# A change to a kernel

A Trainium2 kernel in raw Bass. Each change is traced through the code before it is run; then its result is given, and at the end why.

## The inputs

From the reference program:

~~~python
kernel_name = 'mk_xattn_ffn_d2_seqx_r4_82f186'
~~~

The reference program's inputs, by name, type and shape:

~~~text
x: float32 [4, 1024, 256]
ctx_1024: float32 [4, 77, 256]
mask_BxS2_ik0: int32 [4, 77]
L0_xattn_W_Q: float32 [256, 256]
L0_xattn_b_Q: float32 [256]
L0_xattn_W_K: float32 [256, 256]
L0_xattn_b_K: float32 [256]
L0_xattn_W_V: float32 [256, 256]
L0_xattn_b_V: float32 [256]
L0_xattn_W_O: float32 [256, 256]
L0_xattn_b_O: float32 [256]
L0_ffn_q_node_w: float32 [15, 256]
L0_ffn_q_node_b: float32 [15]
L0_ffn_q_w1: float32 [16, 256, 64]
L0_ffn_q_b1: float32 [16, 64]
L0_ffn_q_w2: float32 [16, 64, 256]
L0_ffn_q_b2: float32 [16, 256]
L0_ffn_k_node_w: float32 [15, 256]
L0_ffn_k_node_b: float32 [15]
L0_ffn_k_w1: float32 [16, 256, 64]
L0_ffn_k_b1: float32 [16, 64]
L0_ffn_k_w2: float32 [16, 64, 256]
L0_ffn_k_b2: float32 [16, 256]
L0_ffn_v_node_w: float32 [15, 256]
L0_ffn_v_node_b: float32 [15]
L0_ffn_v_w1: float32 [16, 256, 64]
L0_ffn_v_b1: float32 [16, 64]
L0_ffn_v_w2: float32 [16, 64, 256]
L0_ffn_v_b2: float32 [16, 256]
L1_xattn_q_w: float32 [256, 256]
L1_xattn_q_b: float32 [256]
L1_xattn_k_w: float32 [256, 256]
L1_xattn_k_b: float32 [256]
L1_xattn_v_w: float32 [256, 256]
L1_xattn_v_b: float32 [256]
L1_ffn_router_w: float32 [256, 8]
L1_ffn_router_b: float32 [8]
L1_ffn_w_c_fc: float32 [8, 256, 1024]
L1_ffn_b_c_fc: float32 [8, 1, 1024]
L1_ffn_w_gate: float32 [8, 256, 1024]
L1_ffn_b_gate: float32 [8, 1, 1024]
L1_ffn_w_c_proj: float32 [8, 1024, 256]
L1_ffn_b_c_proj: float32 [8, 1, 256]
~~~

## The kernel

This version passes the check below. Parts that the changes do not touch are left out, as marked.

~~~python
import concourse.bass as bass
from concourse import mybir
from contextlib import ExitStack
F32 = mybir.dt.float32
BF16 = mybir.dt.bfloat16
I32 = mybir.dt.int32
U32 = mybir.dt.uint32
ALU = mybir.AluOpType
ACT = mybir.ActivationFunctionType
AX = mybir.AxisListType
P = 128
B, SEQ, D = 4, 1024, 256
NT = B * SEQ // P
TPB = SEQ // P
GT = 4
DC = D // P
HEADS, DK, CTX = 16, 16, 77
HH = HEADS // 2
# ... lines 19 to 28 left out
SET_TILES = NT + LEAVES
SET_ROWS = SET_TILES * P
FS = 8
GB = 2
WS = 4
IT_SET = SET_TILES // FS
W1W = DC * LEAF_W + 2
ZR = 16
# ... lines 37 to 47 stand in the diff
    def __init__(self, eng, sem):
        self.eng, self.sem, self.base, self.n = eng, sem, 0, 0
    def restart(self, base):
        self.base, self.n = base, 0
    def count(self, ins):
        self.n += 1
        ins.then_inc(self.sem, 1)
    def wait(self):
        self.eng.wait_ge(self.sem, self.base + self.n)
# ... lines 57 to 59 left out
def xattn_ffn_kernel(nc, x_in, ctx_in, mask_in, xa, ffn, moe, out):
    es = ExitStack()
    with es:
        def sb(name, shape, dt=F32, scope=es):
            return scope.enter_context(nc.sbuf_tensor(name, shape, dt))
        def pb(name, shape, dt=F32, scope=es):
            return scope.enter_context(nc.psum_tensor(name, shape, dt))
        def sem(name):
            return es.enter_context(nc.semaphore(name))
        x = sb("x", [P, NT, D])
        ident = sb("ident", [P, P])
# ... lines 71 to 73 left out
        nw = sb("nw", [P, 2, NT])
        stat_all = sb("stat_all", [P, NT, 6])
        mean_all = sb("mean_all", [P, NT])
        rstd_all = sb("rstd_all", [P, NT])
# ... lines 78 to 89 left out
        zq = sb("zq", [P, NT, D])
# ... lines 91 to 94 left out
        onehot = sb("onehot", [P, NT, LEAVES3], BF16)
        before = sb("before", [P, NT + 1, LEAVES3], BF16)
# ... lines 97 to 101 left out
        expert_id = sb("expert_id", [P, EXPERTS])
        trash = sb("trash", [P, B, TOPK * TPB])
        scan_on = sb("scan_on", [P, EXPERTS, TOPK * TPB])
        cnt_i = sb("cnt_i", [P, LEAVES3], I32)
        padded, incl, base = (sb(n, [P, LEAVES3]) for n in ("padded", "incl", "base"))
        rowt = sb("rowt", [P, TPB, LEAVES3])
        rowf = sb("rowf", [P, 3, TPB])
        row_i = sb("row_i", [P, 3, NT], U32)
        leaff = sb("leaff", [1, 3, SET_TILES])
        leaf_i = sb("leaf_i", [1, 3 * SET_TILES], I32)
        routerw = sb("routerw", [P, DC, EXPERTS])
        routerb = sb("routerb", [P, EXPERTS])
        logit = sb("logit", [P, NT, EXPERTS])
        best = sb("best", [P, NT, 8])
        best_i = sb("best_i", [P, NT, 8], U32)
        choice = sb("choice", [P, NT, TOPK])
        prob = sb("prob", [P, TOPK, NT])
        ohs = sb("ohs", [P, B, EXPERTS, TOPK * TPB], BF16)
        ohb = sb("ohb", [P, B, EXPERTS, TOPK * TPB], BF16)
        upto = sb("upto", [P, EXPERTS, TOPK * TPB])
        xrow = sb("xrow", [P, TOPK * TPB])
        rankt = sb("rankt", [P, EXPERTS, TOPK * TPB])
        rankf = sb("rankf", [P, TOPK * TPB])
        read_i = sb("read_i", [P, B, TOPK * TPB], U32)
# ... lines 126 to 133 stand in the diff
            ctx_sb = sb("ctx_sb", [CTX, B, D], scope=r1)
            ctxT = sb("ctxT", [P, DC, B * CTX], scope=r1)
            wk = {L: sb(f"wk_{L}", [P, DC, D], scope=r1) for L in "ac"}
            wv = {L: sb(f"wv_{L}", [P, DC, D], scope=r1) for L in "ac"}
            kT = {L: sb(f"kT_{L}", [P, DC, B * CTX], scope=r1) for L in "ac"}
# ... lines 139 to 173 left out
                psum_exp = sb("psum_exp", [P, 4], scope=r3)
        with ExitStack() as r5:
            wc = sb("wc", [P, 2, DC, HID], scope=r5)
            wg = sb("wg", [P, 2, DC, HID], scope=r5)
            wp = sb("wp", [P, 2, HID // P, D], scope=r5)
# ... lines 179 to 187 stand in the diff
        yg = dead[:, YS * D:(YS + GS * TOPK) * D].rearrange("p (u k d) -> p u k d", u=GS, k=TOPK)
        st = zq[:].rearrange("p t d -> p (t d)").rearrange("p (a m w) -> p a m w", a=2, m=HID // P)
        psS = pb("psS", [P, 2, 2, 512])
        psT = pb("psT", [P, 2, 512])
        psO = pb("psO", [P, 512])
        psM = pb("psM", [P, 512])
        s_x0 = sem("x_batch0_loaded")
        s_ctx, s_x, s_w, s_mask = sem("ctx_loaded"), sem("x_loaded"), sem("weights_loaded"), sem("mask_loaded")
        s_ident, s_const, s_hs = sem("ident_ready"), sem("consts_ready"), sem("headsel_ready")
        s_poolc = sem("pool_chain")
        p_ctxT, p_ctxTc, p_k, p_kc, p_v, p_vc = (sem(n) for n in
            ("ctxT_done", "ctxT_copied", "k_done", "k_copied", "v_done", "v_copied"))
        s_kb = {L: sem(f"kb_ready_{L}") for L in "ac"}
        s_neg = sem("neg_ready")
        s_out = sem("out_stored")
        s_dve = sem("dve_chain")
        N_ = {}
        for L in "ac":
            for n in ("yT_done", "yT_copied", "q_done", "q_copied", "scores_done", "shifted", "exp_done",
                      "prT_done", "prT_copied", "pv_done", "o_ready", "oT_done", "oT_copied", "wo_done",
                      "y_ready", "x_biased", "x_updated", "chain"):
                N_[L, n] = sem(f"{L}_{n}")
        for L in "bd":
            for n in ("z_ready", "zT_done", "zT_copied", "node_done", "scores_used", "rank_done", "chain"):
                N_[L, n] = sem(f"{L}_{n}")
        for n in ("zT_done", "zT_copied", "w_copied", "h_done", "h_copied", "y_done", "y_copied"):
            N_["f", n] = sem(f"f_{n}")
        for n in ("tr_done", "tr_copied", "scores_done", "bias_ready", "exp_done", "pT_done", "pT_copied", "pv_done",
                  "x_updated", "chain"):
            N_["g", n] = sem(f"g_{n}")
        s_node, s_zeros, s_zfill, s_tables = sem("node_loaded"), sem("zeros_ready"), sem("zero_filled"), sem("tables_ready")
# ... lines 219 to 226 stand in the diff
        s_yload = [sem(f"outputs_gathered{u}") for u in range(GS)]
        s_rows, s_leaf = sem("rows_ready"), sem("leaf_table_ready")
        s_scat = [sem(f"scattered{s}") for s in range(3)]
        s_qgath, s_kgath, s_vgath = sem("queries_gathered"), sem("keys_gathered"), sem("values_gathered")
        s_leafw = [sem(f"leaf_weights_loaded{s}") for s in range(3)]
        s_zload = [sem(f"tiles_loaded{g}") for g in range(FS // GB)]
        s_ystore = [sem(f"y_stored{g}") for g in range(FS // GB)]
# ... lines 234 to 240 left out
        def prep_loads_act(act):
# ... lines 242 to 248 left out
            act.dma_start(x[:, TPB:NT, :], x_v[:, TPB:NT, :]).then_inc(s_x, 16)
        N_W = 14
        def prep_pool(pool):
            ch = Link(pool, s_poolc)
            ch(nc.gpsimd.memset(ident[:], 0.0))
            nc.gpsimd.affine_select(out=ident[:], in_=ident[:], compare_op=ALU.not_equal, fill=1.0, base=0,
                                    pattern=[[-1, P]], channel_multiplier=1).then_inc(s_ident, 1)
            ch(nc.gpsimd.memset(headsel[:], 1.0 / DK ** 0.5))
            ch(nc.gpsimd.affine_select(out=headsel[:], in_=headsel[:], compare_op=ALU.is_ge, fill=0.0, base=0,
                                       pattern=[[-DK, HH]], channel_multiplier=1))
            nc.gpsimd.affine_select(out=headsel[:], in_=headsel[:], compare_op=ALU.is_ge, fill=0.0, base=DK - 1,
                                    pattern=[[DK, HH]], channel_multiplier=-1).then_inc(s_hs, 1)
# ... lines 261 to 266 left out
        def key_blocks(eng, e, L, copied):
            eng.wait_ge(p_kc, copied)
            for b in range(B):
                for j in range(DC):
                    e.tensor_tensor(
# ... lines 272 to 274 left out
                        op=ALU.mult).then_inc(s_kb[L], 1)
        def prep_pe(pe):
            pe.wait_ge(s_ident, 1)
            pe.wait_ge(s_ctx, 16)
            for b in range(B):
                for c in range(DC):
                    i = nc.tensor.transpose(psS[:, c, 0, b * CTX:(b + 1) * CTX], ctx_sb[:, b, c * P:(c + 1) * P],
                                            ident[0:CTX, 0:CTX])
# ... lines 283 to 291 left out
            for n, (L, b) in enumerate((L, b) for L in "ac" for b in range(B)):
                if n >= 2:
                    pe.wait_ge(p_vc, n - 1)
                for c in range(DC):
                    i = nc.tensor.matmul(psT[0:CTX, n % 2, 0:D], ctxT[:, c, b * CTX:(b + 1) * CTX],
                                         wv[L][:, c, :], start=(c == 0), stop=(c == DC - 1))
                i.then_inc(p_v, 1)
        def prep_act(act):
            for c in range(DC):
                act.wait_ge(p_ctxT, c + 1)
                nc.scalar.copy(ctxT[:, c, :], psS[:, c, 0, 0:B * CTX]).then_inc(p_ctxTc, 1)
# ... lines 303 to 307 left out
        def prep_dve(dve):
            dve.wait_ge(s_mask, 16)
            nc.vector.tensor_scalar(neg[:].rearrange("p b s -> p (b s)"), mask_sb[:], 0, NEG,
                                    ALU.is_gt, ALU.mult).then_inc(s_neg, 1)
            dve.wait_ge(s_w, 16 * N_W)
            for n, (L, b) in enumerate((L, b) for L in "ac" for b in range(B)):
                dve.wait_ge(p_v, n + 1)
                nc.vector.tensor_tensor(
                    out=vb[L][:, b, :, 0:DK],
                    in0=psT[0:CTX, n % 2, 0:D].rearrange("p (h d) -> p h d", h=HEADS),
                    in1=bv_bc[L][:].rearrange("p (h d) -> p h d", h=HEADS), op=ALU.add).then_inc(p_vc, 1)
# ... lines 319 to 358 left out
        def front_act(act, L, G, g2, f):
            if f < GT:
                act.wait_ge(N_[L, "yT_done"], GT * G + f + 1)
                nc.scalar.copy(sa["yT"][:, :, f * P:(f + 1) * P],
                               psM[:, 0:D].rearrange("p (c t) -> p c t", c=DC)).then_inc(N_[L, "yT_copied"], 1)
# ... lines 364 to 368 left out
        def xattn_pe(pe, L):
# ... lines 370 to 435 left out
            else:
                pe.wait_ge(N_["g", "tr_copied"], TPB + 2 * NT)
# ... lines 438 to 489 left out
        def normalise(dst, T, m, r):
            return nc.vector.tensor_scalar(dst, x[:, T, :], m, r, ALU.subtract, ALU.mult)
        def xattn_dve(dve, L):
# ... lines 493 to 499 left out
            def step(b, k, first, last):
                n = STEPS * b + k
                if 3 <= k + (0 if first else 3) and k - 3 < STEPS:
                    par, tp, j = (k - 3) % 2, ((k - 3) // 2) % 2, (k - 3) % 2
                    dve.wait_ge(N_[L, "pv_done"], n - 2)
                    pv = psO[:, 0:HH * VW].rearrange("p (h d) -> p h d", h=HH)
                    ch(nc.vector.reciprocal(sa["rinv"][:, par, :], pv[:, :, DK]))
                    if j == 0 and not (first and k < 7):
                        dve.wait_ge(N_[L, "oT_done" if L == "a" else "x_updated"], TPB * b + (k - 3) // 2 - 1)
                    nc.vector.tensor_tensor(
                        out=sa["o"][:, tp, j * P:(j + 1) * P].rearrange("p (h d) -> p h d", h=HH),
                        in0=pv[:, :, 0:DK], in1=sa["rinv"][:, par, :].unsqueeze(2).broadcast_to([P, HH, DK]),
                        op=ALU.mult).then_inc(N_[L, "o_ready"], 1)
                if L == "a" and k % 2 == 1 and not (first and k < 7):
# ... lines 514 to 516 left out
                    nc.vector.tensor_tensor(out=x[:, T, :], in0=psM[:, 0:D], in1=x[:, T, :], op=ALU.add)\
# ... lines 518 to 543 left out
            else:
                dve.wait_ge(N_["g", "x_updated"], NT)
# ... lines 546 to 553 left out
        def xattn_pool(pool, L):
            if L == "a":
                with pool.Fori(0, NT) as T:
                    pool.wait_ge(N_["a", "y_ready"], T + 1)
                    nc.gpsimd.tensor_tensor(out=x[:, T, :], in0=x[:, T, :], in1=bo_bc[:], op=ALU.add)\
                        .then_inc(N_["a", "x_biased"], 1)
            else:
                with pool.Fori(0, NT // 2) as t2:
                    for u in range(2):
                        pool.wait_ge(N_["c", "o_ready"], 4 * t2 + 2 * u + 2)
                        nc.gpsimd.tensor_tensor(out=x[:, 2 * t2 + u, :], in0=x[:, 2 * t2 + u, :],
                                                in1=sa["o"][:, u, :], op=ALU.add).then_inc(N_["c", "x_updated"], 1)
        def route_sync(sp):
            sp.dma_start(nodew[:], ffn["node_w"].rearrange("(c p) n -> p c n", p=P)).then_inc(s_node, 16)
            sp.dma_start(nodeb[:], ffn["node_b"].partition_broadcast(P)).then_inc(s_node, 16)
            sp.dma_start(routerw[:], moe["router_w"].rearrange("(c p) n -> p c n", p=P)).then_inc(s_node, 16)
            sp.dma_start(routerb[:], moe["router_b"].partition_broadcast(P)).then_inc(s_node, 16)
# ... lines 571 to 581 stand in the diff
            ch(nc.gpsimd.affine_select(out=tri[:], in_=tri[:], compare_op=ALU.is_ge, fill=0.0, base=0,
                                       pattern=[[1, P]], channel_multiplier=-1))
            ch(nc.gpsimd.memset(ones_bf[:], 1.0))
            ch(nc.gpsimd.memset(before[:, 0, :], 0.0))
            ch(nc.gpsimd.memset(ones_row[:], 1.0))
            for s in range(3):
                ch(nc.gpsimd.memset(set_leaf0[:, s, :], float(s % 2 * LEAVES)))
            ch(nc.gpsimd.iota(tile_row[:], pattern=[[P, SET_TILES]], base=0, channel_multiplier=0,
                              allow_small_or_imprecise_dtypes=True))
            ch(nc.gpsimd.memset(scan_on[:], 1.0))
# ... lines 592 to 598 stand in the diff
                m = nc.tensor.transpose(psT[:, k % 2, c * P:(c + 1) * P], zq[:, T, c * P:(c + 1) * P], ident[:])
            m.then_inc(N_[L, "zT_done"], 1)
        def score_bank(b):
            return (psO, psM)[b % 2]
        def route_pe(pe, L, w, width, after):
            def scores(b, k):
# ... lines 605 to 626 left out
        def route_act(act, L):
            def body(b, first):
                for k in range(TPB):
                    T = TPB * b + k
                    act.wait_ge(N_[L, "zT_done"], T + 1)
                    if not (first and k < 2):
                        act.wait_ge(N_[L, "node_done"], T - 1)
                    nc.scalar.copy(zT_of[L][:, k % 2], psT[:, k % 2, 0:D].rearrange("p (c t) -> p c t", c=DC))\
                        .then_inc(N_[L, "zT_copied"], 1)
            body(0, True)
            with act.Fori(1, B) as b:
                body(b, False)
        def route_norm(L, b):
            for T in range(TPB * b, TPB * (b + 1)):
                normalise(zq[:, T, :], T, mean_all[:, T:T + 1], rstd_all[:, T:T + 1]).then_inc(N_[L, "z_ready"], 1)
# ... lines 642 to 648 left out
        def tree_dve(dve):
            ch = Link(dve, N_["b", "chain"])
            dve.wait_ge(s_node, 64)
            dve.wait_ge(s_zfill, N_ZFILL)
            dve.wait_ge(N_["a", "x_updated"], NT)
            dve.wait_ge(s_tables, 1)
            ch(nc.vector.tensor_scalar(nodeb[:], nodeb[:], -1.0, None, ALU.mult))
            def batch(b):
# ... lines 657 to 665 left out
                ch.count(nc.vector.tensor_scalar(p1[:, :, 0], bv[:, :, 0], -1.0, 1.0, ALU.mult, ALU.add))
                ch(nc.vector.tensor_scalar(p1[:, :, 1], bv[:, :, 0], 1.0, None, ALU.mult))
                for l in range(1, DEPTH):
# ... lines 669 to 674 left out
                    ch(nc.vector.tensor_tensor(out=dst[:, :, :, 1], in0=src, in1=bv[:, :, w - 1:2 * w - 1], op=ALU.mult))
# ... lines 676 to 690 left out
            for b in range(B):
# ... lines 692 to 697 left out
                nc.vector.tensor_copy(row_i[:, :, b * TPB:(b + 1) * TPB], rowf[:]).then_inc(s_rows, 1)
# ... lines 699 to 703 left out
            nc.vector.tensor_tensor(out=leaf_i[:].rearrange("p (s t) -> p s t", s=3), in0=leaff[:],
                                    in1=set_leaf0[:], op=ALU.add).then_inc(s_leaf, 1)
        def rank_pe(pe):
            pe.wait_ge(s_before, NT)
# ... lines 708 to 715 left out
        def scatter_pool(pool):
            pool.wait_ge(s_zfill, N_ZFILL)
            pool.wait_ge(N_["b", "z_ready"], NT)
            for s in range(3):
                for T in range(NT):
                    if s == 0 and T % TPB == 0:
                        pool.wait_ge(s_rows, T // TPB + 1)
                    nc.gpsimd.indirect_dma_start(
                        out=sorted_in[s][:, :], out_offset=bass.IndirectOffsetOnAxis(ap=row_i[:, s, T:T + 1], axis=0),
                        in_=zq[:, T, :], in_offset=None).then_inc(s_scat[s], 16)
        def gather(pool, dst, s, T, done):
            nc.gpsimd.indirect_dma_start(
                out=dst, out_offset=None, in_=sorted_out[s][:, :],
                in_offset=bass.IndirectOffsetOnAxis(ap=row_i[:, s, T:T + 1], axis=0)).then_inc(done, 16)
        def gather_pool(pool):
            for s in range(3):
                pool.wait_ge(s_scat[s], 16 * NT)
# ... lines 733 to 770 left out
        def ffn_sync(sp):
            def rows(buf, it, g):
                return buf[bass.ds((it * FS + g * GB) * P, GB * P), :].rearrange("(u p) d -> p u d", p=P)
            def load(s, it, g):
                sp.dma_start(zt[:, g * GB:(g + 1) * GB, :], rows(sorted_in[s], it, g)).then_inc(s_zload[g], 16)
            def store(s, it, g):
                sp.wait_ge(N_["f", "y_copied"], s * SET_TILES + (it * FS + (g + 1) * GB))
                sp.dma_start(rows(sorted_out[s], it, g), yt[:, g * GB:(g + 1) * GB, :]).then_inc(s_ystore[g], 16)
            sp.wait_ge(N_["a", "x_updated"], NT)
# ... lines 780 to 782 left out
            for s in range(3):
                sp.wait_ge(s_leafw[s], 32)
                sp.wait_ge(s_scat[s], 16 * NT)
# ... lines 786 to 942 left out
        def sa_act(act):
            def copy_key(b, k, n):
                act.wait_ge(N_["g", "tr_done"], n)
                nc.scalar.copy(kTs[:, b % 2, :, k * P:(k + 1) * P],
                               psM[:, 0:D].rearrange("p (c t) -> p c t", c=DC)).then_inc(N_["g", "tr_copied"], 1)
# ... lines 948 to 951 left out
            def step(b, k, first, last):
# ... lines 953 to 965 left out
                if k - 1 < TPB and not (first and k < 1):
                    if not (first and k < 3):
                        act.wait_ge(N_["g", "pv_done"], n - 2)
                    for h in range(2):
                        act.wait_ge(N_["g", "pT_done"], 2 * (n - 1) + h + 1)
                        nc.scalar.copy(pgT[:, (k - 1) % 2, 4 * h:4 * h + 4, :],
                                       psT[:, h, :].rearrange("p (q t) -> p q t", q=4)).then_inc(N_["g", "pT_copied"], 1)
# ... lines 973 to 976 left out
        def sa_dve(dve):
            ch = Link(dve, N_["g", "chain"])
            def step(b, k, first, last):
                n = TPB * b + k
                if k < TPB:
                    dve.wait_ge(N_["g", "scores_done"], n + 1)
                    par = k % 2
                    ch(nc.vector.tensor_reduce(smax[:, par:par + 1], psS[:, par].rearrange("p h s -> p (h s)"),
# ... lines 985 to 987 left out
                    nc.vector.tensor_scalar(nmax[:, par:par + 1], smax[:, par:par + 1], -SA_SCALE, None, ALU.mult)\
                        .then_inc(N_["g", "bias_ready"], 1)
                if k - 2 < TPB and not (first and k < 2):
# ... lines 991 to 993 left out
                    nc.vector.scalar_tensor_tensor(x[:, T, :], psO[:, 0:D], rsum[:, k % 2:k % 2 + 1], x[:, T, :],
                                                   ALU.mult, ALU.add).then_inc(N_["g", "x_updated"], 1)
            sa_bodies(dve, step, ch, per=2 * TPB)
        def topk_pe(pe, b):
            pe.wait_ge(s_ohs, b + 1)
            o = psS[:, b // 2, b % 2, 0:EXPERTS * TOPK * TPB]
            nc.tensor.matmul(o, tri[:], ohs[:, b].rearrange("p e q -> p (e q)"), start=True, stop=False)
            nc.tensor.matmul(o, ones_bf[:], ohb[:, b].rearrange("p e q -> p (e q)"), start=False, stop=True)\
                .then_inc(s_xrank, 1)
        def topk_act(act):
            act.wait_ge(s_gap, B)
            nc.scalar.activation(prob[:, 1, :], prob[:, 1, :], ACT.Exp).then_inc(s_gexp, 1)
        def topk_dve(dve):
            ch = Link(dve, N_["d", "chain"])
            dve.wait_ge(N_["c", "x_updated"], NT)
            dve.wait_ge(s_node, 16 * 4)
            def batch(b):
                tiles = slice(TPB * b, TPB * (b + 1))
                dve.wait_ge(N_["d", "node_done"], TPB * (b + 1))
                nc.vector.tensor_tensor(
                    out=logit[:, tiles, :],
                    in0=score_bank(b)[:, 0:TPB * EXPERTS].rearrange("p (t e) -> p t e", t=TPB),
                    in1=routerb[:].unsqueeze(1).broadcast_to([P, TPB, EXPERTS]), op=ALU.add)\
# ... lines 1017 to 1023 left out
                nc.vector.tensor_tensor(out=prob[:, 1, tiles], in0=best[:, tiles, 1], in1=best[:, tiles, 0], op=ALU.subtract)\
                    .then_inc(s_gap, 1)
                ch.wait()
                ch(nc.vector.tensor_copy(choice[:, tiles, :], best_i[:, tiles, 0:TOPK]))
                for k in range(TOPK):
                    ch.count(nc.vector.tensor_tensor(
                        out=ohs[:, b, :, k * TPB:(k + 1) * TPB],
                        in0=choice[:, tiles, k].unsqueeze(1).broadcast_to([P, EXPERTS, TPB]),
                        in1=expert_id[:].unsqueeze(2).broadcast_to([P, EXPERTS, TPB]), op=ALU.is_equal))
                ch.wait()
                ch(nc.vector.tensor_tensor_scan(upto[:].rearrange("p e q -> p (e q)"), scan_on[:].rearrange("p e q -> p (e q)"),
                                                ohs[:, b].rearrange("p e q -> p (e q)"), 0.0, ALU.mult, ALU.add))
# ... lines 1036 to 1042 stand in the diff
                    in1=ohs[:, b], op=ALU.mult))
                ch(nc.vector.tensor_reduce(rankf[:], rankt[:].rearrange("p e q -> p q e"), AX.X, ALU.add))
                ch(nc.vector.scalar_tensor_tensor(xrow[:], rankf[:], float(CAP), xrow[:], ALU.min, ALU.add))
                nc.vector.tensor_copy(read_i[:, b, :], xrow[:]).then_inc(s_rows, 1)
                ch(nc.vector.tensor_scalar(rankf[:], rankf[:], float(CAP), None, ALU.is_le))
                ch(nc.vector.tensor_tensor(out=xrow[:], in0=xrow[:], in1=trash[:, b, :], op=ALU.subtract))
                ch(nc.vector.tensor_tensor(out=xrow[:], in0=xrow[:], in1=rankf[:], op=ALU.mult))
                nc.vector.tensor_tensor(out=write_i[:, b, :], in0=xrow[:], in1=trash[:, b, :], op=ALU.add).then_inc(s_rows, 1)
            route_dve(ch, "d", batch)
            dve.wait_ge(s_gexp, 1)
            ch(nc.vector.tensor_scalar(prob[:, 0, :], prob[:, 1, :], 1.0, None, ALU.add))
            ch(nc.vector.reciprocal(prob[:, 0, :], prob[:, 0, :]))
            ch(nc.vector.tensor_tensor(out=prob[:, 1, :], in0=prob[:, 1, :], in1=prob[:, 0, :], op=ALU.mult))
        def dispatch_pool(pool):
            for b in range(B):
                pool.wait_ge(s_rows, B + 2 * (b + 1))
# ... lines 1059 to 1070 stand in the diff
        def turns(eng, body):
            body(0, True, False)
            with eng.Fori(1, EP - 1) as t:
                body(t, False, False)
            body(EP - 1, False, True)
        def moe_sync(sp):
            def load(e, q):
                sp.dma_start(wc[:, q], moe["w_c"][e].rearrange("(c p) h -> p c h", p=P)).then_inc(s_wload[q], 16)
                sp.dma_start(wg[:, q], moe["w_g"][e].rearrange("(c p) h -> p c h", p=P)).then_inc(s_wload[q], 16)
# ... lines 1080 to 1127 stand in the diff
                for q in range(2):
                    for blk, (c0, w) in enumerate(BLOCKS):
                        pos = q * NB + blk
# ... lines 1131 to 1137 stand in the diff
                                pe.wait_ge(N_["e", "gated"], n - 1)
                            for which, wt in enumerate((wc, wg)):
                                for c in range(DC):
                                    m = nc.tensor.matmul(psS[:, m_ % 2, which, 0:w], wt[:, q, c, m_ * P:(m_ + 1) * P],
                                                         xT[:, par, c, 0:w], start=(c == 0), stop=(c == DC - 1))
                                m.then_inc(N_["e", "hg_done"], 1)
                            if m_ == 1 and not (first and pos == 0):
                                pq, pblk = divmod(pos - 1, NB) if pos else (1, NB - 1)
                                outputs(t if pos else t - 1, pq, pblk, first)
                            if m_ == 4:
                                nq, nblk = divmod(pos + 1, NB)
                                if nq < 2:
                                    transposes(t, nq, nblk, first)
                                elif not last:
                                    transposes(t + 1, 0, 0, False)
                if last:
# ... lines 1154 to 1169 stand in the diff
                nc.scalar.activation(st[:, par, m_, 0:w], hg[:, m_ % 2, 0:w], ACT.Silu).then_inc(N_["e", "silu_done"], 1)
            def body(t, first, last):
                for q in range(2):
                    for blk, (c0, w) in enumerate(BLOCKS):
                        pos = q * NB + blk
                        for m_ in range(HCH):
                            n = (t * 2 * NB + pos) * HCH + m_
                            act.wait_ge(N_["e", "hg_done"], 2 * n + 1)
                            if not (first and pos == 0 and m_ < 2):
                                act.wait_ge(N_["e", "gated"], n - 1)
                            nc.scalar.activation(hb[:, m_ % 2, 0:w], psS[:, m_ % 2, 0, 0:w], ACT.Identity,
                                                 bias=bcg[:, q, m_:m_ + 1]).then_inc(N_["e", "h_ready"], 1)
                            if m_ == 0:
                                if pos or not first:
                                    silu(n - 1, (pos + 1) % 2, HCH - 1, BLOCKS[(pos - 1) % NB][1], first)
                            else:
# ... lines 1186 to 1192 stand in the diff
                                if nq < 2:
                                    copies(t, nq, nblk)
                                elif not last:
                                    copies(t + 1, 0, 0)
                if last:
                    silu(EP * 2 * NB * HCH - 1, 1, HCH - 1, BLOCKS[NB - 1][1], False)
            copies(0, 0, 0)
            turns(act, body)
# ... lines 1201 to 1214 stand in the diff
                    for blk, (c0, w) in enumerate(BLOCKS):
                        pos = q * NB + blk
                        for m_ in range(HCH):
                            n = (t * 2 * NB + pos) * HCH + m_
                            dve.wait_ge(N_["e", "hg_done"], 2 * n + 2)
                            dve.wait_ge(N_["e", "h_ready"], n + 1)
                            if not (first and pos == 0 and m_ < 2):
                                dve.wait_ge(N_["e", "silu_done"], n - 1)
                            nc.vector.scalar_tensor_tensor(hg[:, m_ % 2, 0:w], psS[:, m_ % 2, 1, 0:w],
                                                           bcg[:, q, HCH + m_:HCH + m_ + 1], hb[:, m_ % 2, 0:w],
                                                           ALU.add, ALU.mult).then_inc(N_["e", "gated"], 1)
                            if m_ == 1 and not (first and pos == 0):
                                pq, pblk = divmod(pos - 1, NB) if pos else (1, NB - 1)
# ... lines 1228 to 1261 stand in the diff
                sp.dma_start(out_v[:, bass.ds(g * GS, GS), :], x[:, bass.ds(g * GS, GS), :]).then_inc(s_out, 16)
            sp.wait_ge(s_out, 16 * (NT // GS))
        block = es.enter_context(nc.Block())
        @block.sync
        def _(sp):
# ... lines 1267 to 1304 left out
        def _(pe):
# ... lines 1306 to 1312 left out
            route_pe(pe, "d", routerw, EXPERTS, lambda b: topk_pe(pe, b))
            moe_pe(pe)
def kernel(**inputs):
# ... lines 1316 to 1320 left out
    def dram(name, a=None):
        a = np.ascontiguousarray(inputs[name] if a is None else a)
        arrays[f"in_{name}"] = a
        return nc.dram_tensor(f"in_{name}", a.shape, mybir.dt.from_np(a.dtype), kind="ExternalInput").ap()
# ... lines 1325 to 1362 left out
~~~

## The check

Each version is built for the chip and then run in the instruction-level simulator with its race detector on. The run must end, and the outputs must be finite and agree with the reference within bounds. A version can fail by a data race, a semaphore race, a deadlock, NaN or inf, wrong values, a read of memory that it has not written, or a refusal by the build. The simulator fills memory that was never written with NaN and refuses most reads of bytes that still belong to an earlier tile. The race detector takes semaphore waits and drains, with what follows from them, as order. Queue order serves between TensorE's matmuls and transposes, except in the row-tile case below; on another engine it does not order a compute instruction's write after an earlier compute instruction's read, whatever the distance. It also counts as data races, when nothing orders them, two engines on one PSUM bank and 32-partition quadrant, reads included; two matmuls from different row tiles of one tiling mode into one bank and quadrant; and two Pool instructions in which different Q7 cores both read or both write the same 16 partitions, the cores being counted from each operand's start partition. A wait on an engine's compute instruction covers its earlier compute instructions. Most reads of SBUF or PSUM bytes last written under another tensor's name are refused, padding included.

## Change 1, to the kernel above

~~~diff
--- before.py
+++ after.py
@@ -37,11 +37,15 @@
 SA_SCALE = D ** -0.5
 EXPERTS, TOPK = 8, 2
 CAP = int(1.2 * TOPK * SEQ // EXPERTS)
-SLOTS = B * CAP
+PASSES = 2
+BP = B // PASSES
+NTP = NT // PASSES
+SLOTS = BP * CAP
 ROW_TRASH = EXPERTS * SLOTS
-SLOT_ROWS = ROW_TRASH + TOPK * NT * P
-SLOT_FILL = 10240
+SLOT_ROWS = ROW_TRASH + TOPK * NTP * P
+SLOT_FILL = 6144
 HID = 1024
+BT = 3
 YS = 5
 GS = 4
 class Link:
@@ -126,8 +130,8 @@
         write_i = sb("write_i", [P, B, TOPK * TPB], U32)
         sorted_in, sorted_out = ([nc.dram_tensor(f"sorted_{d}{s}", [SET_ROWS, D], F32, kind="Internal").ap()
                                   for s in range(3)] for d in ("in", "out"))
-        slots_in = nc.dram_tensor("slots_in", [SLOT_ROWS, D], F32, kind="Internal").ap()
-        slots_out = nc.dram_tensor("slots_out", [EXPERTS * SLOTS, D], F32, kind="Internal").ap()
+        slots_in, slots_out = ([nc.dram_tensor(f"slots_{d}{p}", [rows, D], F32, kind="Internal").ap()
+                                for p in range(PASSES)] for d, rows in (("in", SLOT_ROWS), ("out", EXPERTS * SLOTS)))
         with ExitStack() as r1:
             kb["a"] = sb("kb_a", [P, B, DC, HH, CTX], scope=r1)
             vb["a"] = sb("vb_a", [CTX, B, HEADS, VW], scope=r1)
@@ -179,9 +183,9 @@
             bcg = sb("bcg", [P, 2, 2 * HID // P], scope=r5)
             bp = sb("bp", [P, 2, D], scope=r5)
             xr = sb("xr", [P, 2, -(-SLOTS // P), D], scope=r5)
-            xT = sb("xT", [P, 2, DC, 512], scope=r5)
-            hb = sb("hb", [P, 2, 512], scope=r5)
-            hg = sb("hg", [P, 2, 512], scope=r5)
+            xT = sb("xT", [P, 2, DC, BT * P], scope=r5)
+            hb = sb("hb", [P, 2, BT * P], scope=r5)
+            hg = sb("hg", [P, 2, BT * P], scope=r5)
         dead = kb["c"][:].rearrange("p b j h s -> p (b j h s)")
         yo = dead[:, 0:YS * D].rearrange("p (u d) -> p u d", u=YS)
         zT_of = {"b": zT, "d": dead[:, 4096:4096 + 2 * DC * P].rearrange("p (u c t) -> p u c t", u=2, c=DC)}
@@ -219,8 +223,9 @@
         for n in ("xT_done", "xT_copied", "hg_done", "h_ready", "gated", "silu_done", "o_done", "o_copied"):
             N_["e", n] = sem(f"e_{n}")
         s_before = sem("tiles_summed")
-        s_ohs, s_xrank, s_gap, s_gexp, s_disp, s_half, s_fin = (sem(n) for n in (
-            "onehots_ready", "slot_ranks_done", "gap_ready", "gap_exp_done", "dispatched", "first_added", "x_final"))
+        s_ohs, s_xrank, s_gap, s_gexp, s_half, s_fin = (sem(n) for n in (
+            "onehots_ready", "slot_ranks_done", "gap_ready", "gap_exp_done", "first_added", "x_final"))
+        s_disp = [sem(f"dispatched{p}") for p in range(PASSES)]
         s_wload = [sem(f"expert_loaded{q}") for q in range(2)]
         s_xload = [sem(f"slots_loaded{q}") for q in range(2)]
         s_ostore = [sem(f"o_stored{u}") for u in range(YS)]
@@ -571,11 +576,11 @@
             sp.wait_ge(s_zeros, 1)
             rows = zq[:, 0:ZR, :]
             n = P * ZR
-            for buf in (*sorted_in, slots_in[0:SLOT_FILL, :]):
+            for buf in (*sorted_in, *(s[0:SLOT_FILL, :] for s in slots_in)):
                 for i in range(buf.shape[0] // n):
                     sp.dma_start(buf[i * n:(i + 1) * n, :].rearrange("(p r) d -> p r d", p=P), rows)\
                         .then_inc(s_zfill, 16)
-        N_ZFILL = 16 * (3 * SET_ROWS + SLOT_FILL) // (P * ZR)
+        N_ZFILL = 16 * (3 * SET_ROWS + PASSES * SLOT_FILL) // (P * ZR)
         def consts_pool(pool, ch):
             nc.gpsimd.memset(zq[:, 0:ZR, :], 0.0).then_inc(s_zeros, 1)
             ch(nc.gpsimd.memset(tri[:], 1.0))
@@ -592,7 +597,8 @@
             ch(nc.gpsimd.memset(scan_on[:, :, 0:1], 0.0))
             ch(nc.gpsimd.iota(expert_id[:], pattern=[[1, EXPERTS]], base=0, channel_multiplier=0,
                               allow_small_or_imprecise_dtypes=True))
-            nc.gpsimd.iota(trash[:], pattern=[[P * TOPK * TPB, B], [P, TOPK * TPB]], base=ROW_TRASH, channel_multiplier=1,
+            nc.gpsimd.iota(trash[:].rearrange("p (h b) q -> p h b q", h=PASSES),
+                           pattern=[[0, PASSES], [P * TOPK * TPB, BP], [P, TOPK * TPB]], base=ROW_TRASH, channel_multiplier=1,
                            allow_small_or_imprecise_dtypes=True).then_inc(s_tables, 1)
         def transposed_z(pe, L, T, k):
             for c in range(DC):
@@ -1036,7 +1042,7 @@
                 nc.vector.tensor_tensor(out=ohb[:, b], in0=upto[:], in1=ohs[:, b], op=ALU.subtract).then_inc(s_ohs, 1)
                 for k in range(TOPK):
                     ch.count(nc.vector.tensor_scalar(xrow[:, k * TPB:(k + 1) * TPB], choice[:, tiles, k],
-                                                     float(SLOTS), float(b * CAP - 1), ALU.mult, ALU.add))
+                                                     float(SLOTS), float(b % BP * CAP - 1), ALU.mult, ALU.add))
                 dve.wait_ge(s_xrank, b + 1)
                 ch(nc.vector.tensor_tensor(
                     out=rankt[:], in0=psS[:, b // 2, b % 2, 0:EXPERTS * TOPK * TPB].rearrange("p (e q) -> p e q", e=EXPERTS),
@@ -1059,12 +1065,12 @@
                 for k in range(TOPK):
                     for t in range(TPB):
                         nc.gpsimd.indirect_dma_start(
-                            out=slots_in[:, :],
+                            out=slots_in[b // BP][:, :],
                             out_offset=bass.IndirectOffsetOnAxis(ap=write_i[:, b, k * TPB + t:k * TPB + t + 1], axis=0),
-                            in_=zq[:, b * TPB + t, :], in_offset=None).then_inc(s_disp, 16)
-        EP = EXPERTS // 2
+                            in_=zq[:, b * TPB + t, :], in_offset=None).then_inc(s_disp[b // BP], 16)
+        EP = PASSES * EXPERTS // 2
         ROWT = -(-SLOTS // P)
-        BLOCKS = [(c, min(512, SLOTS - c)) for c in range(0, SLOTS, 512)]
+        BLOCKS = [(c, min(BT * P, SLOTS - c)) for c in range(0, SLOTS, BT * P)]
         HCH = HID // P
         def rows_of(i):
             return min(P, SLOTS - i * P)
@@ -1080,48 +1086,54 @@
                 sp.dma_start(bcg[:, q], moe["b_cg"][e]).then_inc(s_wload[q], 16)
                 sp.dma_start(wp[:, q], moe["w_p"][e].rearrange("(m p) n -> p m n", p=P)).then_inc(s_wload[q], 16)
                 sp.dma_start(bp[:, q], moe["b_p"][e].partition_broadcast(P)).then_inc(s_wload[q], 16)
-            def load_x(e, q):
+            def load_x(p, e, q):
                 n = (ROWT - 1) * P
-                sp.dma_start(xr[:, q, 0:ROWT - 1, :], slots_in[bass.ds(e * SLOTS, n), :].rearrange("(i p) d -> p i d", p=P))\
+                sp.dma_start(xr[:, q, 0:ROWT - 1, :], slots_in[p][bass.ds(e * SLOTS, n), :].rearrange("(i p) d -> p i d", p=P))\
                     .then_inc(s_xload[q], 16)
-                sp.dma_start(xr[0:SLOTS - n, q, ROWT - 1, :], slots_in[bass.ds(e * SLOTS + n, SLOTS - n), :])\
+                sp.dma_start(xr[0:SLOTS - n, q, ROWT - 1, :], slots_in[p][bass.ds(e * SLOTS + n, SLOTS - n), :])\
                     .then_inc(s_xload[q], 16)
             sp.wait_ge(N_["c", "x_updated"], NT)
             for q in range(2):
                 load(q, q)
-            sp.wait_ge(s_disp, 16 * TOPK * NT)
+            sp.wait_ge(s_disp[0], 16 * TOPK * NTP)
             for q in range(2):
-                load_x(q, q)
-            with sp.Fori(1, EP) as t:
+                load_x(0, q, q)
+            with sp.Fori(1, EP // 2) as t:
                 for q in range(2):
                     sp.wait_ge(N_["e", "o_copied"], t * (2 * ROWT) + (q - 1) * ROWT)
                     load(2 * t + q, q)
-                    load_x(2 * t + q, q)
+                    load_x(0, 2 * t + q, q)
+            with sp.Fori(0, EP // 2) as t:
+                for q in range(2):
+                    sp.wait_ge(N_["e", "o_copied"], t * (2 * ROWT) + (EP * ROWT + (q - 1) * ROWT))
+                    load(2 * t + q, q)
+                    sp.wait_ge(s_disp[1], 16 * TOPK * NTP)
+                    load_x(1, 2 * t + q, q)
         def moe_pe(pe):
             NB = len(BLOCKS)
             def transposes(t, q, blk, first):
                 if blk == 0:
                     pe.wait_ge(s_xload[q], 32 * (t + 1))
-                for i in range(blk * 4, min(blk * 4 + 4, ROWT)):
+                for i in range(blk * BT, min(blk * BT + BT, ROWT)):
                     n = t * (2 * ROWT) + (q * ROWT + i)
                     if not (first and n < 2):
                         pe.wait_ge(N_["e", "xT_copied"], n - 1)
                     r = rows_of(i)
                     for c in range(DC):
-                        m = nc.tensor.transpose(psT[:, i % 2, c * P:c * P + r], xr[0:r, q, i, c * P:(c + 1) * P], ident[0:r, 0:r])
+                        m = nc.tensor.transpose(psT[:, (q * ROWT + i) % 2, c * P:c * P + r], xr[0:r, q, i, c * P:(c + 1) * P], ident[0:r, 0:r])
                     m.then_inc(N_["e", "xT_done"], 1)
             def outputs(t, q, blk, first):
-                for i in range(blk * 4, min(blk * 4 + 4, ROWT)):
+                for i in range(blk * BT, min(blk * BT + BT, ROWT)):
                     n = t * (2 * ROWT) + (q * ROWT + i)
                     r = rows_of(i)
-                    if i == blk * 4:
+                    if i == blk * BT:
                         pe.wait_ge(N_["e", "silu_done"], ((t * 2 + q) * NB + blk + 1) * HCH)
                     if not (first and n < 2):
                         pe.wait_ge(N_["e", "o_copied"], n - 1)
                     par = (q * NB + blk) % 2
-                    po = (psO, psM)[i % 2]
+                    po = (psO, psM)[(q * ROWT + i) % 2]
                     for m_ in range(HCH):
-                        m = nc.tensor.matmul(po[0:r, 0:D], st[:, par, m_, (i % 4) * P:(i % 4) * P + r], wp[:, q, m_, :],
+                        m = nc.tensor.matmul(po[0:r, 0:D], st[:, par, m_, (i % BT) * P:(i % BT) * P + r], wp[:, q, m_, :],
                                              start=(m_ == 0), stop=(m_ == HCH - 1))
                     m.then_inc(N_["e", "o_done"], 1)
             def body(t, first, last):
@@ -1131,7 +1143,7 @@
                         par = pos % 2
                         if blk == 0:
                             pe.wait_ge(s_wload[q], 80 * (t + 1))
-                        pe.wait_ge(N_["e", "xT_copied"], t * (2 * ROWT) + (q * ROWT + min(blk * 4 + 4, ROWT)))
+                        pe.wait_ge(N_["e", "xT_copied"], t * (2 * ROWT) + (q * ROWT + min(blk * BT + BT, ROWT)))
                         for m_ in range(HCH):
                             n = (t * 2 * NB + pos) * HCH + m_
                             if not (first and pos == 0 and m_ < 2):
@@ -1154,16 +1166,17 @@
                     outputs(t, 1, NB - 1, False)
             pe.wait_ge(s_xload[0], 32)
             transposes(0, 0, 0, True)
+            pe.wait_ge(s_rows, 3 * B)
             turns(pe, body)
         def moe_act(act):
             NB = len(BLOCKS)
             def copies(t, q, blk):
-                for i in range(blk * 4, min(blk * 4 + 4, ROWT)):
+                for i in range(blk * BT, min(blk * BT + BT, ROWT)):
                     n = t * (2 * ROWT) + (q * ROWT + i)
                     r = rows_of(i)
                     act.wait_ge(N_["e", "xT_done"], n + 1)
-                    nc.scalar.copy(xT[:, (q * NB + blk) % 2, :, (i % 4) * P:(i % 4) * P + r],
-                                   psT[:, i % 2, 0:DC * P].rearrange("p (c t) -> p c t", c=DC)[:, :, 0:r])\
+                    nc.scalar.copy(xT[:, (q * NB + blk) % 2, :, (i % BT) * P:(i % BT) * P + r],
+                                   psT[:, (q * ROWT + i) % 2, 0:DC * P].rearrange("p (c t) -> p c t", c=DC)[:, :, 0:r])\
                         .then_inc(N_["e", "xT_copied"], 1)
             def silu(n, par, m_, w, first):
                 act.wait_ge(N_["e", "gated"], n + 1)
@@ -1186,7 +1199,7 @@
                                 if m_ == 1 and not (first and pos < 2):
                                     a, b_ = divmod(pos - 2, NB) if pos >= 2 else (1, pos - 2 + NB)
                                     tt = t if pos >= 2 else t - 1
-                                    act.wait_ge(N_["e", "o_done"], tt * (2 * ROWT) + (a * ROWT + min(b_ * 4 + 4, ROWT)))
+                                    act.wait_ge(N_["e", "o_done"], tt * (2 * ROWT) + (a * ROWT + min(b_ * BT + BT, ROWT)))
                                 silu(n - 1, pos % 2, m_ - 1, w, first)
                             if m_ == 4:
                                 nq, nblk = divmod(pos + 1, NB)
@@ -1201,14 +1214,14 @@
         def moe_dve(dve):
             NB = len(BLOCKS)
             def outputs(t, q, blk, first):
-                for i in range(blk * 4, min(blk * 4 + 4, ROWT)):
+                for i in range(blk * BT, min(blk * BT + BT, ROWT)):
                     n = t * (2 * ROWT) + (q * ROWT + i)
                     r = rows_of(i)
                     dve.wait_ge(N_["e", "o_done"], n + 1)
                     if not (first and n < YS):
                         k = (2 * t + q) * (ROWT // YS) + i // YS
                         dve.wait_ge(s_ostore[i % YS], k * 16)
-                    nc.vector.tensor_tensor(out=yo[0:r, i % YS, :], in0=(psO, psM)[i % 2][0:r, 0:D], in1=bp[0:r, q, :],
+                    nc.vector.tensor_tensor(out=yo[0:r, i % YS, :], in0=(psO, psM)[(q * ROWT + i) % 2][0:r, 0:D], in1=bp[0:r, q, :],
                                             op=ALU.add).then_inc(N_["e", "o_copied"], 1)
             def body(t, first, last):
                 for q in range(2):
@@ -1228,34 +1241,55 @@
                                 outputs(t if pos else t - 1, pq, pblk, first)
                 if last:
                     outputs(t, 1, NB - 1, False)
-            turns(dve, body)
-            with dve.Fori(0, NT // GS) as g:
+            def combine(T, g, u):
+                dve.wait_ge(s_yload[u], 32 * (g + 1))
+                nc.vector.scalar_tensor_tensor(x[:, T, :], yg[:, u, 0, :], prob[:, 0, bass.ds(T, 1)], x[:, T, :],
+                                               ALU.mult, ALU.add).then_inc(s_half, 1)
+                dve.wait_ge(s_half, T + 1)
+                nc.vector.scalar_tensor_tensor(x[:, T, :], yg[:, u, 1, :], prob[:, 1, bass.ds(T, 1)], x[:, T, :],
+                                               ALU.mult, ALU.add).then_inc(s_fin, 1)
+            body(0, True, False)
+            with dve.Fori(1, EP // 2 + 1) as t:
+                body(t, False, False)
+            with dve.Fori(EP // 2 + 1, EP - 1) as t:
+                body(t, False, False)
                 for u in range(GS):
-                    T = g * GS + u
-                    dve.wait_ge(s_yload[u], 32 * (g + 1))
-                    ch_fin = nc.vector.scalar_tensor_tensor(x[:, T, :], yg[:, u, 0, :], prob[:, 0, bass.ds(T, 1)], x[:, T, :],
-                                                            ALU.mult, ALU.add)
-                    ch_fin.then_inc(s_half, 1)
-                    dve.wait_ge(s_half, T + 1)
-                    nc.vector.scalar_tensor_tensor(x[:, T, :], yg[:, u, 1, :], prob[:, 1, bass.ds(T, 1)], x[:, T, :],
-                                                   ALU.mult, ALU.add).then_inc(s_fin, 1)
+                    combine((t - EP // 2 - 1) * GS + u, t - EP // 2 - 1, u)
+            body(EP - 1, False, True)
+            for u in range(GS):
+                combine((EP // 2 - 2) * GS + u, EP // 2 - 2, u)
+            with dve.Fori(EP // 2 - 1, NT // GS) as g:
+                for u in range(GS):
+                    combine(g * GS + u, g, u)
         def moe_pool(pool):
-            with pool.Fori(0, EXPERTS) as e:
+            def store(p, e, n):
                 for i in range(ROWT):
                     r = rows_of(i)
-                    pool.wait_ge(N_["e", "o_copied"], e * ROWT + i + 1)
-                    pool.dma_start(slots_out[bass.ds(e * SLOTS + i * P, r), :], yo[0:r, i % YS, :])\
+                    pool.wait_ge(N_["e", "o_copied"], n * ROWT + i + 1)
+                    pool.dma_start(slots_out[p][bass.ds(e * SLOTS + i * P, r), :], yo[0:r, i % YS, :])\
                         .then_inc(s_ostore[i % YS], 16)
-            for u in range(YS):
-                pool.wait_ge(s_ostore[u], 16 * EXPERTS * ROWT // YS)
-            for T in range(NT):
+            def pass_stored(p):
+                for u in range(YS):
+                    pool.wait_ge(s_ostore[u], 16 * (p + 1) * EXPERTS * ROWT // YS)
+            def gathers(T):
                 if T >= GS:
                     pool.wait_ge(s_fin, T - GS + 1)
                 for k in range(TOPK):
                     nc.gpsimd.indirect_dma_start(
-                        out=yg[:, T % GS, k, :], out_offset=None, in_=slots_out[:, :],
+                        out=yg[:, T % GS, k, :], out_offset=None, in_=slots_out[T // NTP][:, :],
                         in_offset=bass.IndirectOffsetOnAxis(ap=read_i[:, T // TPB, k * TPB + T % TPB:k * TPB + T % TPB + 1], axis=0))\
                         .then_inc(s_yload[T % GS], 16)
+            with pool.Fori(0, EXPERTS) as e:
+                store(0, e, e)
+            pass_stored(0)
+            for e in range(EXPERTS):
+                store(1, e, EXPERTS + e)
+                if e % 2:
+                    for u in range(GS):
+                        gathers(e // 2 * GS + u)
+            pass_stored(1)
+            for T in range(NTP, NT):
+                gathers(T)
         def final_sync(sp):
             with sp.Fori(0, NT // GS) as g:
                 sp.wait_ge(s_fin, g * GS + GS)
~~~

### Trace

1. Hunks in order.
- Constants: PASSES 2, BP 2, NTP 16, SLOTS = BP*CAP, SLOT_FILL 6144, BT 3.
- slots_in and slots_out become one DRAM tensor per pass.
- xT, hb, hg shrink from width 512 to 384.
- s_disp becomes a list of two.
- The zero fill covers both slots_in buffers, and N_ZFILL follows.
- The trash iota gets a repeated pass dimension.
- xrow uses `b % BP`.
- Dispatch picks the buffer and semaphore by `b // BP`.
- EP becomes 8 and BLOCKS steps by 384.
- moe_sync loads x in two passes, the first after s_disp[0] only.
- PE/ACT/DVE indexing uses BT and the parity `q * ROWT + i`; PE gains `pe.wait_ge(s_rows, 3 * B)`.
- DVE interleaves combine with pass 1; Pool interleaves stores with gathers.

2. Sizes. CAP = int(307.2) = 307, SLOTS = 614, ROWT = 5, last tile 102 rows. BLOCKS = (0,384), (384,230), so NB = 2 and HCH = 8. Block 0 holds tiles 0..2 and block 1 holds tiles 3, 4. ROW_TRASH = 4912 and SLOT_ROWS = 9008. The fill of 6144 is three chunks of 2048 and covers 4912. N_ZFILL adds 2*6144 rows, matching the extra DMAs.

3. Trash and row indices. The iota's largest value is 4912 + 2048 + 1920 + 127 = 9007, inside 9008. The view has three free dimensions, matching the three pattern entries. For b = 3 the offset is 1*307 - 1, so expert 7 ends at 7*614 + 307 + 306 = 4911. Batches 2 and 3 repeat the rows of 0 and 1, but in the other DRAM tensor. Indices hold.

4. Parities. With NB = 2, pos runs 0..3 per t, so `pos % 2` stays consistent across t. n = 10t + 5q + i has the parity of `q * ROWT + i`, so "wait n - 1" guards the right psT half and the right one of psO/psM. The old `i % 2` would have failed with ROWT odd; the new expressions agree in PE, ACT and DVE.

5. PSUM at the start of the MoE. With only pass 0 awaited, could PE write psS while DVE still reads ranks of batches 2 and 3? `pe.wait_ge(s_rows, 3 * B)` needs 12: four from the tree and two for each of four batches, the last being write_i of batch 3, which follows the rank and logit reads on DVE. The first transposes precede that wait but only touch psT. Their order after the last routing copies depends on route_pe lines that are left out. psS, psO and psM are closed by the wait.

6. Loads. Pass 0, t = 1, q = 0 waits o_copied >= 5, meaning expert 0 is finished; q = 1 waits 10. Pass 1, t = 0, q = 0 waits 80 - 5 = 75, meaning expert 14 of 16 in the count (index 14, buffer 0 of round 7 in pass 0)? Corrected: pass 0 is only 8 experts of 5 tiles, 40 copies in all, and EP*ROWT = 8*5 = 40. So the wait is 40 - 5 = 35, expert 6 finished, as needed. s_xload and s_wload reach 32*(t+1) and 80*(t+1) with t to 7. Good.

7. The staging buffer st. `st = zq[:].rearrange("p t d -> p (t d)").rearrange("p (a m w) -> p a m w", a=2, m=HID // P)`. zq has 32*256 = 8192 elements per partition, so a = 0 is elements 0..4095 (tiles 0..15, batches 0 and 1) and a = 1 is 4096..8191 (tiles 16..31, batches 2 and 3). Dispatch reads those tiles: `in_=zq[:, b * TPB + t, :]` with `.then_inc(s_disp[b // BP], 16)`. Silu writes them: `nc.scalar.activation(st[:, par, m_, 0:w], ...)`.
Question: what orders the par = 1 write after the dispatch reads of batches 2 and 3?

8. Following the first par = 1 write. It is at t = 0, pos = 1, m_ = 1: `silu(n - 1, pos % 2, m_ - 1, w, first)` with n = 9, writing st[:, 1, 0, 0:230], which is zq elements 4096..4325, inside tile 16. ACT's o_done wait is skipped, since `first and pos < 2`. Silu waits gated >= 9. Gated comes from DVE, which waits hg_done, h_ready and silu_done. hg_done comes from PE, which waits s_wload, xT_copied and s_rows >= 12. xT_copied leads back to s_xload and so to `sp.wait_ge(s_disp[0], 16 * TOPK * NTP)`: 512, the 32 scatters of batches 0 and 1.

9. Does s_rows help? It is incremented by DVE when write_i is ready. Pool's wait for batch 3 is `s_rows >= B + 2 * (b + 1)` = 12, the very value PE waits for. So PE is released at the moment Pool may only begin issuing batch 3's 16 scatters. They read tiles 24..31 and complete on s_disp[1].

10. Who waits s_disp[1]? In the printed code only `sp.wait_ge(s_disp[1], 16 * TOPK * NTP)` in the second load loop, before load_x(1, ...). That comes after par 1 has been written many times in pass 0. Pool's in-order issue of its stores after the scatters does not by itself order this silu: the Trainium skill, on DMA, says the author's ordering is the completion semaphore. The s_ostore waits on DVE start at n >= 5, later than this silu. The old code's wait on all of 16*TOPK*NT before any load_x closed this path; the split removed it. ACT's own stream before moe_act is left out, but its routing waits s_gap, not the dispatch.

11. So the ACT write to zq tiles 16 and beyond and the Pool-issued DMA reads of the same SBUF bytes are unordered. Batch 3 makes the overlap real: 16 scatters, each with its fixed cost near two microseconds overall, run against PE's first two blocks. The par = 0 writes are safe, tiles 0..15 being covered by s_disp[0].

12. The combine. Pool gathers group 0 after store of expert 9, whose last block DVE copies early in body t = 5; combine group 0 is at the end of t = 5. Group 1 follows expert 11 (t = 6), group 2 expert 13, combined after t = 7; group 3 follows expert 15, and T = 12 waits s_fin >= 9, met by group 2's combine. DVE's remaining loop runs g = 3..7. No cycle. `pass_stored(0)` waits 128 per slot and gates the gathers from slots_out0. yo (0..1279) and yg (1280..3327) lie apart from zT d (4096..4607) in dead.

13. Weighing. The indices, fills, parities and combine hold. The lone fault is in st's second half: Silu overwrites normalised rows of batches 2 and 3 while their scatters may be reading them. On the detector's terms this pair is unordered on every schedule; corrupt slot contents would only be a consequence, met later. The forecast is a data race between the ACT write of st[:, 1] and the dispatch reads of zq.

Verdict before the run: it fails with a data race (chance of passing: 6 in 100).

### Result

The version failed with a data race.

~~~text
RaceCondition: Single-core race (core 0)
WRITE(zq) without proper synchronization with prior op READ(zq) that updates dispatched1 to 144, but this WRITE only waited on dispatched1 >= 0. The prior op is SDMA packets on SWDGE queue 0 (qPoolDynamic) engines 0,1,2,3,4,5,6,7,8,9,10,11,12,13,14,15 (#232 on engine 0).
Prior Instruction I-1509 :  PL DMACopy out=[dt.float32@slots_in1_set:[[256, 9008], [1, 256]]] in=[dt.float32@zq_set+4096:[[8192, 128], [1, 256]], dt.uint32@write_i_set+40:[[64, 128], [1, 1]], R[Pool_last_index_1507]] queue=qPoolDynamic mode=Copy oob_is_err=True cce_op=AluOpType.bypass single_packet=False ant_dge_precooked=False  update:S[dispatched1]+=16
Current Instruction I-4826 : ACT Activation wait:S[e_gated]>=9 out=[dt.float32@zq_set+4096:[[8192, 128], [1, 230]]] in=[dt.float32@hg_set:[[768, 128], [1, 230]], 0, 1, 0] func=ActivationFunctionType.Silu  update:S[e_silu_done]++1
~~~

## Trying a fix

Steps 8 to 11 found this fault: ACT's I-4826 writes `zq_set+4096` after `e_gated` 9 while Pool's I-1509, tile 16's scatter raising `dispatched1` to 144, may still read it. The first par 1 Silu needs the full `s_disp[1]`; waiting there keeps pass 0's early start.

~~~diff
--- before.py
+++ after.py
@@ -1201,4 +1201,6 @@
                                     tt = t if pos >= 2 else t - 1
                                     act.wait_ge(N_["e", "o_done"], tt * (2 * ROWT) + (a * ROWT + min(b_ * BT + BT, ROWT)))
+                                if first and pos == 1 and m_ == 1:
+                                    act.wait_ge(s_disp[1], 16 * TOPK * NTP)
                                 silu(n - 1, pos % 2, m_ - 1, w, first)
                             if m_ == 4:
~~~

The wait for 512 covers all 32 scatters of batches 2 and 3, and every later par 1 write follows on ACT. Pool issues them before `moe_pool` and they depend only on routing, so no cycle appears. 512 is the final count, so no uncounted increment remains. Par 0 is covered by `s_disp[0]`. The remaining risk is a second fault in the interleaved combine or the early start of pass 0, which this stop hid. Chance of passing: 85 in 100.

The patched version passed the check.

The run confirms that the race is gone and that the combine builds and ends correctly; the patched version was not run on a chip. The patch cures the fault. It gives up overlap: ACT stops at pos 1 until batch 3's scatters finish, though planes 0 to 3 touch only batch 2. "Pool issues them before `moe_pool`" rests on left-out block lines.

## Why change 1 failed

The passing kernel had the same alias of `st` on `zq`, protected by `sp.wait_ge(s_disp, 16 * TOPK * NT)`, 1024, before any `load_x`. The deciding rule comes from the Trainium skill, on DMA: only the full completion count shows that a DMA is done; ready indices do not show that a scatter has read its rows. A chip is exposed too (not run): a late scatter could send Silu values to `slots_in1`.

The trace in hindsight. The forecast before the first run was right. Steps 7 to 10 decided it, and they hold.

Step 6 first says "80 - 5 = 75"; EP*ROWT is 8*5 = 40, so the wait is 35, as the same step then corrects.

Step 11 stresses batch 3, while the reported scatter belongs to batch 2; the first odd write touches only tile 16. Later planes, m_ 4 to 7, do reach batch 3.

Step 5 rests partly on left-out routing lines. The patched version leaves those lines as they were and passes, which settles that doubt for the simulator.

To carry over. When a wait on all DMAs is split into per-pass waits, list every use, under any name, of the DMAs' source and destination bytes. Check that each engine write to source bytes, and each engine access to destination bytes, still follows a completion wait that covers the DMAs on those bytes.
